# A change to a kernel

A Trainium2 kernel in raw Bass. Each change is traced through the code before it is run; then its result is given, and at the end why.

## The inputs

The reference program's inputs, by name, type and shape:

~~~text
x: float32 [1, 1024, 128]
ctx_1024: float32 [1, 6404, 128]
mask_BxSxS2_bk1: bool [1, 1024, 6404]
L0_xattn_Wq: float32 [128, 128]
L0_xattn_bq: float32 [128]
L0_xattn_Wk: float32 [128, 128]
L0_xattn_bk: float32 [128]
L0_xattn_Wv: float32 [128, 128]
L0_xattn_bv: float32 [128]
L0_xattn_Wo: float32 [128, 128]
L0_xattn_bo: float32 [128]
L0_ffn_gate_w: float32 [8, 128]
L0_ffn_w1: float32 [512, 8, 128]
L0_ffn_b1: float32 [8, 512]
L0_ffn_w2: float32 [128, 8, 512]
L0_ffn_b2: float32 [8, 128]
~~~

## The kernel

This version passes the check below. Parts that the changes do not touch are left out, as marked.

~~~python
import concourse.bass as bass
from concourse import mybir
from contextlib import ExitStack
F32 = mybir.dt.float32
BF16 = mybir.dt.bfloat16
U8 = mybir.dt.uint8
U16 = mybir.dt.uint16
I32 = mybir.dt.int32
ACT = mybir.ActivationFunctionType
ALU = mybir.AluOpType
AX = mybir.AxisListType
P = 128
S, D, H = 1024, 128, 16
HD = D // H
S2 = 6404
E, F = 8, 512
QT = S // P
FT = F // P
T = -(-S2 // P)
PAD = T * P - S2
KW = T * P
SCALE = float(HD) ** -0.5
BIG = 2.0 ** 100
# ... lines 24 to 29 stand in the diff
        def sb(name, shape, dt):
            return es.enter_context(nc.sbuf_tensor(name, shape, dt))
        def sem(name):
            return es.enter_context(nc.semaphore(name))
        kparts_dram = nc.dram_tensor("kparts_dram", (3, P, P), BF16, kind="Internal").ap()
        qparts_dram = nc.dram_tensor("qparts_dram", (3, P, S), BF16, kind="Internal").ap()
        mask_u8 = sb("mask_u8", [P, QT, KW], U8)
        ctx_sb = sb("ctx_sb", [P, T, D], F32)
        x_sb = sb("x_sb", [P, QT, D], F32)
        arenaA = sb("arenaA", [P, 4096], F32)
        arenaB = sb("arenaB", [P, 4, 1024], F32)
        qS = sb("qS", [P, H, S], BF16)
        arenaC = sb("arenaC", [P, 1664], F32)
        wT = sb("wT", [P, 4, D], F32)
# ... lines 44 to 46 left out
        w1T = sb("w1T", [P, E, FT, P], F32)
        w2T = sb("w2T", [P, E, FT, D], F32)
        brow = sb("brow", [1, 4, D], F32)
        ones = sb("ones", [P, 512], F32)
        ident = sb("ident", [P, P], F32)
        identb = sb("identb", [P, P], BF16)
        nbig = sb("nbig", [P, P], BF16)
        maskT = sb("maskT", [P, 2, S], BF16)
        stat = sb("stat", [P, 6, QT], F32)
        cbuf = sb("cbuf", [P, D], F32)
        cT = sb("cT", [P, P], F32)
        kres = sb("kres", [P, 2, P], F32)
        kparts = sb("kparts", [P, 3, P], BF16)
        knext = sb("knext", [P, H, P], BF16)
# ... lines 61 to 66 stand in the diff
        hot = sb("hot", [64, 64], F32)
        plan = sb("plan", [1, 72], I32)
        s2row = sb("s2row", [1, P], F32)
# ... lines 70 to 76 left out
        tmax = peak[:, 0:128].rearrange("p (h t) -> p h t", t=QT)
        rmax = peak[:, 768:896].rearrange("p (h t) -> p h t", t=QT)
        mres = peak[:, 128:384].rearrange("p (a k) -> p a k", a=2)
        mparts = peak[:, 384:576].bitcast(BF16).rearrange("p (c k) -> p c k", c=3)
        mpT = peak[:, 576:768].bitcast(BF16).rearrange("p (c k) -> p c k", c=3)
        xn = arenaA[:, 0:1024].rearrange("p (t d) -> p t d", d=D)
# ... lines 83 to 88 stand in the diff
        gate_raw = early[0:E, 1536:1664]
        b1_raw = early[0:E, 1664:2176]
# ... lines 91 to 97 stand in the diff
        x2 = after[:, 0:1024].rearrange("p (t d) -> p t d", d=D)
        xn2 = after[:, 1024:2048].rearrange("p (t d) -> p t d", d=D)
        x2T = after[:, 2048:3072]
        ctxq = after[:, 3072:4096].rearrange("p (t d) -> p t d", d=D)
        ctxqT = after[:, 4096:5120]
# ... lines 103 to 108 stand in the diff
        bank = es.enter_context(nc.psum_tensor("bank", [P, 8, 512], F32))
        maskT_ps = bank[:, 7, :].bitcast(BF16)
        b6 = bank[:, 6, :]
        names = ("x_in w_in row_in gate_in b1_in b2_in w1_in w2_in ctx_in ctxpad mask_in pad const ln "
                 "sqrt xnT_ps xT_sb q_ps q_sb qw qr qzero wt_ps wt_sb wtb_ps wtb_sb "
                 "and_ cs cs_ps cs_sb pl_ps pl_sb plan_ready act_ev pe_w acc0 "
# ... lines 115 to 122 stand in the diff
        def _(sp):
            sp.dma_start(x_sb[:, :, :], x.rearrange("a (p t) d -> p (a t) d", t=QT)).then_inc(s["x_in"], 16)
            for i, w in enumerate((Wq, Wk, Wv, Wo)):
# ... lines 126 to 131 stand in the diff
            sp.wait_ge(s["q_sb"], 4)
            sp.dma_start(qparts_dram.rearrange("c p q -> p c q"), qparts[:, :, :]).then_inc(s["qw"], 16)
            sp.wait_ge(s["qw"], 16)
            sp.wait_ge(s["qzero"], 1)
            for c in range(NC):
                sp.dma_start(qS[c * HD:(c + 1) * HD, :, :],
                             qparts_dram[c // 3, :, :].rearrange("(h d) q -> d h q", d=HD)).then_inc(s["qr"], 16)
            def key_rows(i, chain, written, read, copied):
                sp.wait_ge(chain, i * 4 + 4)
                sp.dma_start(kparts_dram.rearrange("c p k -> p c k"), kparts[:, :, :]).then_inc(written, 16)
                sp.wait_ge(written, i * 16 + 16)
                sp.sem_inc(s["sp_at"], 1)
                sp.wait_ge(copied, i + 1)
                for c in range(NC):
                    sp.dma_start(knext[c * HD:(c + 1) * HD, :, :],
                                 kparts_dram[c % 3, :, :].rearrange("(h d) k -> d h k", d=HD)).then_inc(read, 16)
# ... lines 148 to 171 stand in the diff
            nc.gpsimd.memset(ident[:, :], 0.0).then_inc(s["const"], 1)
            pool.wait_ge(s["const"], 1)
            nc.gpsimd.affine_select(out=ident[:, :], in_=ident[:, :], compare_op=ALU.not_equal, fill=1.0,
                                    base=0, pattern=[[-1, P]], channel_multiplier=1).then_inc(s["const"], 1)
            nc.gpsimd.memset(ones[:, :], 1.0).then_inc(s["const"], 1)
            nc.gpsimd.memset(s2row[:, :], float(S2)).then_inc(s["const"], 1)
            pool.wait_ge(s["const"], 4)
            nc.gpsimd.tensor_copy(identb[:, :], ident[:, :]).then_inc(s["const"], 1)
            nc.gpsimd.memset(nbig[:, :], 0.0).then_inc(s["const"], 1)
            nc.gpsimd.memset(tri[:, :], 1.0).then_inc(s["const"], 1)
            pool.wait_ge(s["const"], 7)
            nc.gpsimd.affine_select(out=nbig[:, :], in_=nbig[:, :], compare_op=ALU.not_equal, fill=-BIG,
                                    base=0, pattern=[[-1, P]], channel_multiplier=1).then_inc(s["const"], 1)
            nc.gpsimd.affine_select(out=tri[:, :], in_=tri[:, :], compare_op=ALU.is_gt, fill=0.0,
                                    base=0, pattern=[[1, 64]], channel_multiplier=-1).then_inc(s["const"], 1)
            nc.gpsimd.iota(iota_s[:, :], [[1, 64]], base=0, channel_multiplier=0,
                           allow_small_or_imprecise_dtypes=True).then_inc(s["const"], 1)
            nc.gpsimd.iota(iota_p[:, :], [[0, 1]], base=0, channel_multiplier=1,
                           allow_small_or_imprecise_dtypes=True).then_inc(s["const"], 1)
            nc.gpsimd.iota(iota_e[:, :], [[0, QT], [1, E]], base=0, channel_multiplier=0,
                           allow_small_or_imprecise_dtypes=True).then_inc(s["const"], 1)
            nc.gpsimd.memset(mask_u8[:, :, 0:PAD], 1).then_inc(s["pad"], 1)
            nc.gpsimd.memset(ctx_sb[:, 0, :], 0.0).then_inc(s["ctxpad"], 1)
            pool.wait_ge(s["ctxpad"], 1)
            pool.dma_start(ctx_sb[PAD:P, 0, :], ctx_in[0, 0:P - PAD, :]).then_inc(s["ctx_in"], 16)
            nc.gpsimd.memset(qS[64:P, :, :].bitcast(F32), 0.0).then_inc(s["qzero"], 1)
# ... lines 198 to 213 stand in the diff
                pool.wait_ge(ct, i + 1)
# ... lines 215 to 226 stand in the diff
            c = [0]
            def step(ins):
                c[0] += 1
                ins.then_inc(done, 1)
                dve.wait_ge(done, c[0])
            mean, var, root, inv, t1 = (stat[:, k, :] for k in range(5))
            step(nc.vector.tensor_reduce(mean, xin, axis=AX.X, op=ALU.add))
# ... lines 234 to 245 left out
        def parts3(dve, dst, src, res, chain, base):
            nc.vector.tensor_copy(dst[0], src).then_inc(chain, 1)
            dve.wait_ge(chain, base + 1)
            nc.vector.tensor_tensor(res[0], src, dst[0], ALU.subtract).then_inc(chain, 1)
            dve.wait_ge(chain, base + 2)
            nc.vector.tensor_copy(dst[1], res[0]).then_inc(chain, 1)
            dve.wait_ge(chain, base + 3)
            nc.vector.tensor_tensor(dst[2], res[0], dst[1], ALU.subtract).then_inc(chain, 1)
        @block.vector
        def _(dve):
            dve.wait_ge(s["x_in"], 16)
            layer_norm(dve, x_sb[:, :, :], xn, sq, s["ln"], s["sqrt"])
            for k in range(2):
                dve.wait_ge(s["xnT_ps"], k + 1)
                nc.vector.tensor_copy(xT[:, 512 * k:512 * k + 512], bank[:, k, :]).then_inc(s["xT_sb"], 1)
# ... lines 261 to 276 stand in the diff
                dve.wait_ge(s["and_"], c)
                nc.vector.tensor_tensor(av[:, :, 0:w], av[:, :, 0:w], av[:, :, w:2 * w], ALU.bitwise_and).then_inc(s["and_"], 1)
                c += 1
            dve.wait_ge(s["and_"], c)
            ab = and_acc[:, :].bitcast(U8).rearrange("p (t b) -> p t b", b=P)[:, :, 0:4]
            nc.vector.tensor_reduce(cnt4[:, :], ab, axis=AX.X, op=ALU.add).then_inc(s["pl_sb"], 1)
            dve.wait_ge(s["pl_ps"], 1)
            nc.vector.tensor_scalar(tcol[0:T, 0:1], b6[0:T, 0:1], 4.0 * P - 0.5, None, ALU.is_lt).then_inc(s["pl_sb"], 1)
            dve.wait_ge(s["pl_ps"], 2)
            nc.vector.tensor_copy(tcol[0:T, 1:2], b6[0:T, 1:2]).then_inc(s["pl_sb"], 1)
            dve.wait_ge(s["pl_sb"], 3)
# ... lines 288 to 295 stand in the diff
            dve.wait_ge(s["cs_ps"], 2)
            nc.vector.tensor_copy(vsrow[:, :], b6[0:1, 256:384]).then_inc(s["cs_sb"], 1)
# ... lines 298 to 341 stand in the diff
                key_parts(i, s["ct"], s["ctsb"], s["kv"], s["kch"])
            def key_copy(i):
                dve.wait_ge(s["kr"], i * 144 + 144)
                nc.vector.tensor_copy(kcur[:, :, :], knext[:, :, :]).then_inc(s["kc"], 1)
# ... lines 346 to 348 left out
            def value_copy():
                nc.vector.tensor_copy(vcur[:, :, 0:HD], b6[:, 2 * P:3 * P].rearrange("p (h d) -> p h d", d=HD)).then_inc(s["vc"], 1)
            def add(i, k):
                dve.wait_ge(s["pv"], i * 8 + k + 3)
                dve.wait_ge(s["ac"], i * 8 + k + 2)
# ... lines 354 to 360 stand in the diff
            value_copy()
            mask_copy(0)
            with dve.Fori(0, n) as i:
                for k in range(8):
                    if k >= 1:
                        add(i, k - 1)
# ... lines 367 to 370 left out
                    if k == 6:
                        dve.wait_ge(s["qk"], i * 16 + 16)
                        key_copy(i + 1)
                add(i, 7)
                value_copy()
            dve.wait_ge(s["ac"], n * 8 + 2)
            nc.vector.memset(stat[:, 5, :], 0.0).then_inc(s["fin_x"], 1)
            for hf in range(2):
# ... lines 379 to 385 stand in the diff
                if hf:
                    dve.wait_ge(s["u_dve"], 5)
                nc.vector.tensor_scalar(flag, U[:, :, HD], 0.0, None, ALU.is_equal).then_inc(s["u_dve"], 1)
                dve.wait_ge(s["u_dve"], c0 + 1)
                nc.vector.scalar_tensor_tensor(weight, flag, float(S2), U[:, :, HD], ALU.mult, ALU.add).then_inc(s["u_dve"], 1)
# ... lines 391 to 393 left out
                last.then_inc(s["u_dve"], 1)
                dve.wait_ge(s["u_dve"], c0 + 3)
                nc.vector.tensor_tensor(cq, tmp, U[:, :, 0:HD], ALU.add)
                nc.vector.reciprocal(inv, weight).then_inc(s["u_dve"], 1)
                dve.wait_ge(s["u_dve"], c0 + 4)
                nc.vector.tensor_tensor(cq, cq, over(inv), ALU.mult).then_inc(s["u_dve"], 1)
# ... lines 400 to 438 left out
            for k in range(2):
                dve.wait_ge(s["gT_ps"], k + 1)
                nc.vector.tensor_copy(epi_e[:, 512 * k:512 * k + 512], bank[0:E, k, :]).then_inc(s["gT_sb"], 1)
            dve.wait_ge(s["b2ps"], 1)
            nc.vector.tensor_tensor(x2, x2, bank[:, 2:4, :].rearrange("p a (t d) -> p (a t) d", d=D), ALU.add).then_inc(s["yacc"], 1)
            for e in range(E):
                for t in range(QT):
                    dve.wait_ge(s["yps"], e * QT + t + 1)
                    dve.wait_ge(s["yacc"], max(1, (e - 1) * QT + t + 2))
                    last = nc.vector.scalar_tensor_tensor(x2[:, t, :], bank[:, 6 + t % 2, 0:P], ge[9][:, t, e:e + 1], x2[:, t, :],
                                                          ALU.mult, ALU.add).then_inc(s["yacc"], 1)
        @block.scalar
        def _(act):
            act.wait_ge(s["ln"], 6)
            nc.scalar.activation(stat[:, 2, :], stat[:, 1, :], ACT.Sqrt).then_inc(s["sqrt"], 1)
            act.wait_ge(s["wt_ps"], 1)
            nc.scalar.activation(wT[:, :, :], bank[:, 4, :].rearrange("p (a b) -> p a b", a=4), ACT.Copy).then_inc(s["wt_sb"], 1)
# ... lines 456 to 465 stand in the diff
            with act.Fori(0, n) as i:
                for u in range(16):
                    act.wait_ge(s["qk"], i * 16 + u + 1)
# ... lines 469 to 476 stand in the diff
                for k in range(2 * FT):
                    c = e * 2 * FT + k
                    act.wait_ge(s["hps"], c + 1)
                    if e >= 2 and k == 0:
                        act.wait_ge(s["yps"], (e - 1) * QT)
                    nc.scalar.activation(hT[:, e % 2, k // 2, 512 * (k % 2):512 * (k % 2) + 512], bank[:, 4 + c % 2, :],
                                         ACT.Gelu_apprx_tanh, bias=b1T[:, k // 2, e:e + 1]).then_inc(s["hact"], 1)
        @block.tensor
        def _(pe):
            mm = nc.tensor.matmul
            pe.wait_ge(s["const"], 12)
# ... lines 488 to 498 left out
            for k in range(2):
                pe.wait_ge(s["xT_sb"], k + 1)
                mm(bank[:, 2 + k, :], wT[:, 0, :], xT[:, 512 * k:512 * k + 512], start=True, stop=False)
                last = mm(bank[:, 2 + k, :], brow[0:1, 0, :], ones[0:1, :], start=False, stop=True)
            last.then_inc(s["q_ps"], 1)
            pe.wait_ge(s["gate_in"], 16)
            pe.wait_ge(s["b1_in"], 16)
            last = nc.tensor.transpose(bank[:, 5, 0:E], gate_raw[:, :], ident[0:E, 0:E])
            for a in range(FT):
# ... lines 508 to 523 stand in the diff
            mm(b6[0:T, 1:2], tri[0:T, 0:T], tcol[0:T, 0:1], start=True, stop=True).then_inc(s["pl_ps"], 1)
# ... lines 525 to 530 stand in the diff
            mm(b6[0:1, 256:384], csT[:, :], wT[:, 2, :], start=True, stop=True).then_inc(s["cs_ps"], 1)
            pe.wait_ge(s["cs_sb"], 3)
            mm(b6[:, 384:512], ones[0:1, 0:P], vsrow[0:1, :], start=True, stop=False)
            mm(b6[:, 384:512], s2row[0:1, :], brow[0:1, 2, :], start=False, stop=True).then_inc(s["cs_ps"], 1)
            pe.wait_ge(s["cs_sb"], 4)
            pe.wait_ge(s["plan_ready"], 1)
            pe.wait_ge(s["pl_sb"], 5)
            n = pe.value_load(plan[0:1, 64:65], min_val=1, max_val=T)
            def project(i, cb, ct, ctsb, kv, values):
                pe.wait_ge(cb, i + 1)
                nc.tensor.transpose(b6[:, 0:P], cbuf[:, :], ident[:, :]).then_inc(ct, 1)
                pe.wait_ge(ctsb, i + 1)
                mm(b6[:, P:2 * P], wT[:, 1, :], cT[:, :], start=True, stop=False)
                last = mm(b6[:, P:2 * P], brow[0:1, 1, :], ones[0:1, 0:P], start=False, stop=True)
                if values:
                    mm(b6[:, 2 * P:3 * P], cT[:, :], wT[:, 2, :], start=True, stop=False)
# ... lines 547 to 578 stand in the diff
            def scores(i, u, ui, tile_of):
                pe.wait_ge(s["ex"], i * 16 + ui + 1)
                kk = u // 2
                for a in range(2):
# ... lines 583 to 585 left out
                    last = mm(o, kcur[:, h, :], qS[:, h, cols], start=False, stop=True)
                last.then_inc(s["qk"], 1)
            def mask_turn(i):
                pe.wait_ge(s["mb"], i + 1)
                for t in range(QT):
                    last = nc.tensor.transpose(maskT_ps[:, t * P:(t + 1) * P], mbf[:, t, :], identb[:, :])
# ... lines 592 to 598 stand in the diff
            scores(0, 1, 1, 0)
            with pe.Fori(0, n) as i:
                for k in range(8):
# ... lines 602 to 607 left out
                    pe.wait_ge(s["ac"], i * 8 + k + 1)
                    if k == 0:
                        pe.wait_ge(s["vc"], i + 1)
                    for j in range(4):
                        last = mm(bank[32 * j:32 * j + 32, 4 + k % 2, :], vcur[:, 4 * (k // 2) + j, :],
                                  arenaB[:, (2 * k + j // 2) % 4, 512 * (j % 2):512 * (j % 2) + 512], start=True, stop=True,
                                  tile_position=(0, 32 * j))
                    last.then_inc(s["pv"], 1)
                    if k == 1:
# ... lines 617 to 622 stand in the diff
                for t in range(4):
                    for gg in range(4):
                        q = (4 * hf + t) * P
                        last = nc.tensor.transpose(bank[:, 4 * hf + t, gg * P:(gg + 1) * P], accU[:, gg, q:q + P], ident[:, :])
                last.then_inc(s["u_ps"], 1)
            for t in range(QT):
                pe.wait_ge(s["u_dve"], 5 * (t // 4) + 5)
# ... lines 630 to 641 stand in the diff
                if t % 4 == 3:
                    last.then_inc(s["x2T_ps"], 1)
            pe.wait_ge(s["x2T_sb"], 2)
            for t in range(QT):
                last = mm(bank[:, 2, t * E:(t + 1) * E], x2T[:, t * P:(t + 1) * P], gateT[:, :], start=True, stop=True)
            last.then_inc(s["lg"], 1)
            def up(e):
                for k in range(2 * FT):
                    c = e * 2 * FT + k
                    if c >= 2:
                        pe.wait_ge(s["hact"], c - 1)
                    mm(bank[:, 4 + c % 2, :], w1T[:, e, k // 2, :], x2T[:, 512 * (k % 2):512 * (k % 2) + 512],
                       start=True, stop=True).then_inc(s["hps"], 1)
# ... lines 655 to 696 left out
~~~

## The check

Each version is built for the chip and then run in the instruction-level simulator with its race detector on. The run must end, and the outputs must be finite and agree with the reference within bounds. A version can fail by a data race, a semaphore race, a deadlock, NaN or inf, wrong values, a read of memory that it has not written, or a refusal by the build. The simulator fills memory that was never written with NaN and refuses most reads of bytes that still belong to an earlier tile.

## Change 1, to the kernel above

~~~diff
--- before.py
+++ after.py
@@ -24,6 +24,9 @@
 EPS = 1e-5
 GATE_STEPS = 18
 NC = 9
+CHUNKS = -(-T // 4)
+BOUND = 40.0
+CTX_CUTS = [(1, 12), (12, 24), (24, 36), (36, T)]
 SHIFT_ROW = 96
 def build(nc, x, ctx_in, mask, Wq, bq, Wk, bk, Wv, bv, Wo, bo, gate_w, w1, b1, w2, b2, out):
     with ExitStack() as es:
@@ -61,6 +64,9 @@
         vcur = sb("vcur", [P, H, 32], F32)
         cnt4 = sb("cnt4", [P, T], F32)
         tcol = sb("tcol", [64, 4], F32)
+        headsel = sb("headsel", [P, H], F32)
+        norms = sb("norms", [H, 24], F32)
+        bound = sb("bound", [1, 4], F32)
         tri = sb("tri", [64, 64], F32)
         iota_s = sb("iota_s", [64, 64], F32)
         iota_p = sb("iota_p", [64, 1], F32)
@@ -83,6 +89,7 @@
         sq = arenaA[:, 1024:2048].rearrange("p (t d) -> p t d", d=D)
         qres = [arenaA[:, 1024:2048]]
         qparts = arenaA[:, 2048:3584].bitcast(BF16).rearrange("p (c q) -> p c q", c=3)
+        ctx_cT = w2T[:, :, :, :].rearrange("p e a d -> p (e a d)")[:, 0:1024].rearrange("p (b k) -> p b k", b=2)
         early = w2T[:, :, :, :].rearrange("p e a d -> p (e a d)")
         xT = early[:, 0:1024]
         wraw = early[:, 1024:1536].rearrange("p (a d) -> p a d", a=4)
@@ -91,7 +98,7 @@
         and_acc = arenaC[:, 0:KW // 4].bitcast(I32)
         kcur = arenaC[:, 0:1024].bitcast(BF16).rearrange("p (h k) -> p h k", h=H)
         mbf = arenaC[:, 1024:1536].bitcast(BF16).rearrange("p (t k) -> p t k", t=QT)
-        w2raw = arenaA[:, :].rearrange("p (e f) -> p e f", e=E)
+        w2raw = qS[:, 0:8, :].rearrange("p h q -> p (h q)").bitcast(F32).rearrange("p (e f) -> p e f", e=E)
         accU = arenaA[:, :].rearrange("p (g q) -> p g q", g=4)
         w1raw = arenaB[:, :, :].rearrange("p a (e d) -> p a e d", e=E)
         after = ctx_sb[:, :, :].rearrange("p t d -> p (t d)")
@@ -103,6 +110,7 @@
         sq2 = after[:, 5120:6144].rearrange("p (t d) -> p t d", d=D)
         g = after[:, 5120:5888].rearrange("p (a b) -> p a b", a=12)
         epi_e = after[0:E, 3072:4096]
+        squares = early[:, 2176:3200].rearrange("p (b k) -> p b k", b=2)
         hT = mask_u8[:, :, :].rearrange("p t k -> p (t k)").bitcast(F32)[:, 0:8192].rearrange(
             "p (b t q) -> p b t q", b=2, t=FT)
         maskw = mask_u8[:, :, :].bitcast(I32)
@@ -115,8 +123,9 @@
                  "m_cb m_ct m_ctsb m_kv m_kch m_kw m_kr m_kc m_mb m_qk m_red m_max m_fin m_finT m_finsb shift "
                  "cb ct ctsb kv kch kw kr kc vc mb mt mc qk ex pv ac "
                  "u_ps u_dve cq_ps cq_sb at_ps x2s ln2 sqrt2 x2T_ps x2T_sb lg gt gtexp gT_ps gT_sb "
-                 "hps hact yps yacc b2ps moe outs kinit vinit fin_x sp_at pool_at").split()
+                 "hps hact yps yacc b2ps moe outs kinit vinit fin_x sp_at pool_at dve_at pe_at hs qn_ps qn kn_ps kn bd bd_ps bd_sqrt bd_row kones sqr cc_ps cc_sb kk_ps qk_end").split()
         s = {n: sem(n) for n in names}
+        ctx_in_s = [sem(f"ctx_in{k}") for k in range(len(CTX_CUTS))]
         mask_in = [sem(f"mask_in{t}") for t in range(QT)]
         block = es.enter_context(nc.Block())
         @block.sync
@@ -126,6 +135,9 @@
                 sp.dma_start(wraw[:, i, :], w).then_inc(s["w_in"], 16)
             for i, b in enumerate((bq, bk, bv, bo)):
                 sp.dma_start(brow[0:1, i, :], b.rearrange("(a n) -> a n", a=1)).then_inc(s["row_in"], 16)
+            c = ctx_in[0, P - PAD:S2, :].rearrange("(t p) d -> p t d", p=P)
+            for k, (t0, t1) in enumerate(CTX_CUTS):
+                sp.dma_start(ctx_sb[:, t0:t1, :], c[:, t0 - 1:t1 - 1, :]).then_inc(ctx_in_s[k], 16)
             m = mask.rearrange("a (p t) k -> p (a t) k", t=QT)
             for t in range(QT):
                 sp.dma_start(mask_u8[:, t, PAD:KW], m[:, t, :]).then_inc(mask_in[t], 16)
@@ -148,24 +160,30 @@
             sp.wait_ge(s["plan_ready"], 1)
             n = sp.value_load(plan[0:1, 64:65], min_val=1, max_val=T)
             sp.wait_ge(s["kinit"], 1)
-            with sp.Fori(0, n + 1) as i:
-                key_rows(i, s["m_kch"], s["m_kw"], s["m_kr"], s["m_kc"])
-            sp.wait_ge(s["m_kr"], n * 144 + 144)
-            sp.sem_inc(s["sp_at"], 1)
-            for c in range(3):
-                sp.wait_ge(s["m_finsb"], 1)
-                sp.dma_start(qS[SHIFT_ROW + c:SHIFT_ROW + c + 1, :, :].rearrange("a h (t q) -> a (h t) q", q=P),
-                             mpT[:, c, :]).then_inc(s["shift"], 16)
+            general = sp.value_load(plan[0:1, 65:66], min_val=0, max_val=1)
+            with sp.If(general):
+                with sp.Fori(0, n + 1) as i:
+                    key_rows(i, s["m_kch"], s["m_kw"], s["m_kr"], s["m_kc"])
+                sp.wait_ge(s["m_kr"], n * 144 + 144)
+                sp.sem_inc(s["sp_at"], 1)
+                for c in range(3):
+                    sp.wait_ge(s["m_finsb"], 1)
+                    sp.dma_start(qS[SHIFT_ROW + 1 + c:SHIFT_ROW + 2 + c, :, :].rearrange("a h (t q) -> a (h t) q", q=P),
+                                 mpT[:, c, :]).then_inc(s["shift"], 16)
             with sp.Fori(0, n + 1) as i:
                 key_rows(i, s["kch"], s["kw"], s["kr"], s["kc"])
+            sp.wait_ge(s["ac"], n * 8 + 2)
+            sp.sem_inc(s["sp_at"], 1)
+            sp.wait_ge(s["vc"], n + 1)
+            sp.sem_inc(s["sp_at"], 1)
+            sp.wait_ge(s["qk_end"], 1)
+            sp.dma_start(w1raw, w1.rearrange("(a p) e d -> p a e d", p=P)).then_inc(s["w1_in"], 16)
+            sp.dma_start(w2raw, w2).then_inc(s["w2_in"], 16)
             sp.wait_ge(s["yacc"], E * QT + 1)
             sp.dma_start(out.rearrange("a (p t) d -> p (a t) d", t=QT), x2).then_inc(s["outs"], 16)
             sp.wait_ge(s["outs"], 16)
         @block.gpsimd
         def _(pool):
-            pool.dma_start(ctx_sb[:, 1:T, :], ctx_in[0, S2 - (T - 1) * P:S2, :].rearrange("(t p) d -> p t d", p=P)
-                           ).then_inc(s["ctx_in"], 16)
-            pool.dma_start(w1raw, w1.rearrange("(a p) e d -> p a e d", p=P)).then_inc(s["w1_in"], 16)
             pool.dma_start(gate_raw[:, :], gate_w).then_inc(s["gate_in"], 16)
             pool.dma_start(b1_raw[:, :], b1).then_inc(s["b1_in"], 16)
             pool.dma_start(b2_sb[:, :], b2).then_inc(s["b2_in"], 16)
@@ -198,16 +216,14 @@
             pool.wait_ge(s["qzero"], 1)
             nc.gpsimd.memset(knext[64:P, :, :].bitcast(F32), 0.0).then_inc(s["qzero"], 1)
             pool.wait_ge(s["qzero"], 2)
-            nc.gpsimd.memset(knext[SHIFT_ROW:SHIFT_ROW + 3, :, :], 1.0).then_inc(s["kinit"], 1)
-            pool.wait_ge(s["kinit"], 1)
+            nc.gpsimd.memset(knext[SHIFT_ROW:SHIFT_ROW + 4, :, :], 1.0).then_inc(s["kones"], 1)
+            pool.wait_ge(s["kones"], 1)
+            nc.gpsimd.memset(qS[SHIFT_ROW:SHIFT_ROW + 1, :, :], 1.0).then_inc(s["qzero"], 1)
+            pool.wait_ge(s["qzero"], 3)
             nc.gpsimd.memset(vcur[:, :, :], 0.0).then_inc(s["qzero"], 1)
-            pool.wait_ge(s["qzero"], 3)
+            pool.wait_ge(s["qzero"], 4)
             nc.gpsimd.memset(vcur[:, :, HD:HD + 1], 1.0).then_inc(s["vinit"], 1)
-            pool.wait_ge(s["wtb_sb"], 8)
-            pool.wait_ge(s["qw"], 16)
-            pool.dma_start(w2raw, w2.rearrange("d e f -> d e f")).then_inc(s["w2_in"], 16)
             pool.wait_ge(s["plan_ready"], 1)
-            pool.wait_ge(s["ctx_in"], 32)
             n = pool.value_load(plan[0:1, 64:65], min_val=1, max_val=T)
             def tile_in(i, cb, ct, mb, mask_used, per_tile):
                 tile = pool.value_load(plan[0:1, bass.ds(i, 1)], min_val=0, max_val=T - 1)
@@ -215,12 +231,14 @@
                 nc.gpsimd.tensor_copy(cbuf[:, :], ctx_sb[:, bass.ds(tile, 1), :].rearrange("p a d -> p (a d)")).then_inc(cb, 1)
                 pool.wait_ge(mask_used, i * per_tile + 1)
                 nc.gpsimd.tensor_copy(mbf[:, :, :], mask_u8[:, :, bass.ds(tile * P, P)]).then_inc(mb, 1)
-            with pool.Fori(0, n + 1) as i:
-                tile_in(i, s["m_cb"], s["m_ct"], s["m_mb"], s["m_qk"], 16)
-            pool.wait_ge(s["m_ct"], n + 2)
-            pool.sem_inc(s["pool_at"], 1)
-            pool.wait_ge(s["m_mb"], n + 1)
-            pool.sem_inc(s["pool_at"], 1)
+            general = pool.value_load(plan[0:1, 65:66], min_val=0, max_val=1)
+            with pool.If(general):
+                with pool.Fori(0, n + 1) as i:
+                    tile_in(i, s["m_cb"], s["m_ct"], s["m_mb"], s["m_qk"], 16)
+                pool.wait_ge(s["m_ct"], n + 2)
+                pool.sem_inc(s["pool_at"], 1)
+                pool.wait_ge(s["m_mb"], n + 1)
+                pool.sem_inc(s["pool_at"], 1)
             with pool.Fori(0, n + 1) as i:
                 tile_in(i, s["cb"], s["ct"], s["mb"], s["mt"], 1)
         def layer_norm(dve, xin, xout, scratch, done, sqrt_done):
@@ -261,16 +279,30 @@
             dve.wait_ge(s["q_ps"], 1)
             qp = bank[:, 2:4, :].rearrange("p a b -> p (a b)")
             parts3(dve, [qparts[:, k, :] for k in range(3)], qp, [qres[0]], s["q_sb"], 0)
+            dve.wait_ge(s["const"], 12)
+            nc.vector.tensor_reduce(headsel[:, :], ident[:, :].rearrange("p (h d) -> p h d", d=HD), axis=AX.X, op=ALU.add).then_inc(s["hs"], 1)
+            dve.wait_ge(s["qn_ps"], 1)
+            nc.vector.tensor_reduce(norms[:, 16:18], bank[0:H, 6:8, :], axis=AX.X, op=ALU.max).then_inc(s["qn"], 1)
+            def key_norms(c):
+                dve.wait_ge(s["kn_ps"], c + 1)
+                nc.vector.tensor_reduce(norms[:, c:c + 1], bank[0:H, 2 + c % 2, 0:min(512, KW - 512 * c)], axis=AX.X, op=ALU.max).then_inc(s["kn"], 1)
             dve.wait_ge(s["pad"], 1)
             dve.wait_ge(mask_in[0], 16)
             for t in range(1, QT):
                 dve.wait_ge(mask_in[t], 16)
                 if t > 1:
                     dve.wait_ge(s["and_"], t - 1)
+                for k in range(2 * t - 2, 2 * t if t < QT - 1 else CHUNKS):
+                    key_norms(k)
                 nc.vector.tensor_tensor(and_acc[:, :], maskw[:, 0, :] if t == 1 else and_acc[:, :], maskw[:, t, :],
                                         ALU.bitwise_and).then_inc(s["and_"], 1)
             c = QT - 1
             w = P // 4
+            dve.wait_ge(s["kn"], CHUNKS)
+            nc.vector.tensor_reduce(norms[:, 18:19], norms[:, 0:CHUNKS], axis=AX.X, op=ALU.max).then_inc(s["bd"], 1)
+            nc.vector.tensor_reduce(norms[:, 19:20], norms[:, 16:18], axis=AX.X, op=ALU.max).then_inc(s["bd"], 1)
+            dve.wait_ge(s["bd"], 2)
+            nc.vector.tensor_tensor(norms[:, 20:21], norms[:, 18:19], norms[:, 19:20], ALU.mult).then_inc(s["bd"], 1)
             av = and_acc[:, :].rearrange("p (t w) -> p t w", w=w)
             while w > 1:
                 w //= 2
@@ -288,8 +320,14 @@
             nc.vector.tensor_scalar(hot[0:T, :], iota_s[0:T, :], tcol[0:T, 1:2], tcol[0:T, 0:1], ALU.is_equal, ALU.mult).then_inc(s["pl_sb"], 1)
             dve.wait_ge(s["pl_ps"], 3)
             nc.vector.tensor_copy(plan[0:1, 0:64], b6[0:1, 64:128]).then_inc(s["pl_sb"], 1)
-            nc.vector.tensor_scalar(plan[0:1, 64:65], b6[0:1, 128:129], 1.0, None, ALU.max).then_inc(s["plan_ready"], 1)
-            dve.wait_ge(s["ctx_in"], 32)
+            nc.vector.tensor_scalar(plan[0:1, 64:65], b6[0:1, 128:129], 1.0, None, ALU.max).then_inc(s["pl_sb"], 1)
+            dve.wait_ge(s["bd_ps"], 1)
+            nc.vector.tensor_reduce(bound[:, 0:1], bank[0:1, 4, 0:H], axis=AX.X, op=ALU.max).then_inc(s["bd"], 1)
+            dve.wait_ge(s["bd_sqrt"], 1)
+            nc.vector.tensor_scalar(bound[:, 2:3], bound[:, 1:2], BOUND / SCALE, None, ALU.is_le).then_inc(s["bd"], 1)
+            dve.wait_ge(s["bd"], 5)
+            nc.vector.tensor_scalar(plan[0:1, 65:66], bound[:, 2:3], -1.0, 1.0, ALU.mult, ALU.add).then_inc(s["bd"], 1)
+            nc.vector.scalar_tensor_tensor(bound[:, 3:4], bound[:, 1:2], -1.0, bound[:, 2:3], ALU.mult, ALU.mult).then_inc(s["plan_ready"], 1)
             nc.vector.tensor_reduce(csum[:, :], ctx_sb[:, :, :].rearrange("p t d -> p d t"), axis=AX.X, op=ALU.add).then_inc(s["cs_sb"], 1)
             dve.wait_ge(s["cs_ps"], 1)
             nc.vector.tensor_copy(csT[:, :], b6[:, 200:201]).then_inc(s["cs_sb"], 1)
@@ -298,44 +336,50 @@
             dve.wait_ge(s["cs_ps"], 3)
             nc.vector.tensor_copy(vsumB[:, :], b6[:, 384:512]).then_inc(s["cs_sb"], 1)
             dve.wait_ge(s["plan_ready"], 1)
+            dve.wait_ge(s["bd_row"], 1)
+            dve.wait_ge(s["kones"], 1)
+            nc.vector.tensor_copy(knext[SHIFT_ROW:SHIFT_ROW + 1, :, :].rearrange("p h k -> p (h k)"), bank[SHIFT_ROW:SHIFT_ROW + 1, 7, 0:1].broadcast_to([1, H * P])).then_inc(s["kinit"], 1)
             n = dve.value_load(plan[0:1, 64:65], min_val=1, max_val=T)
-            nc.vector.memset(rmax[:, :, :], -4.0 * BIG).then_inc(s["m_max"], 1)
             def key_parts(i, ct, ctsb, kv, kch):
                 dve.wait_ge(ct, i + 2)
                 nc.vector.tensor_copy(cT[:, :], b6[:, 0:P]).then_inc(ctsb, 1)
                 dve.wait_ge(kv, i + 1)
                 parts3(dve, [kparts[:, k, :] for k in range(3)], b6[:, P:2 * P], [kres[:, 0, :]], kch, i * 4)
-            dve.sem_inc(s["m_kc"], 1)
-            dve.sem_inc(s["m_red"], 2)
-            def key_parts_max(i):
-                key_parts(i, s["m_ct"], s["m_ctsb"], s["m_kv"], s["m_kch"])
-            key_parts_max(0)
-            with dve.Fori(0, n) as i:
-                dve.wait_ge(s["m_kr"], i * 144 + 144)
-                dve.wait_ge(s["m_qk"], i * 16 + 1)
-                nc.vector.tensor_copy(kcur[:, :, :], knext[:, :, :]).then_inc(s["m_kc"], 1)
-                for u in range(16):
-                    t, hh = u // 2, u % 2
-                    dve.wait_ge(s["m_qk"], i * 16 + u + 2)
-                    if u == 0:
-                        dve.wait_ge(s["m_max"], i + 1)
-                    nc.vector.tensor_reduce(tmax[:, 8 * hh:8 * hh + 8, t], bank[:, 2 * hh:2 * hh + 2, :].rearrange("p a (h k) -> p (a h) k", k=P),
-                                            axis=AX.X, op=ALU.max).then_inc(s["m_red"], 1)
-                    if u == 3:
-                        dve.wait_ge(s["m_kw"], i * 16 + 16)
-                        key_parts_max(i + 1)
-                dve.wait_ge(s["m_red"], i * 16 + 18)
-                nc.vector.tensor_tensor(rmax[:, :, :], rmax[:, :, :], tmax[:, :, :], ALU.max).then_inc(s["m_max"], 1)
-            dve.wait_ge(s["m_max"], n + 1)
-            m2 = rmax[:, :, :].rearrange("p h t -> p (h t)")
-            nc.vector.tensor_scalar(mres[:, 0, :], m2, -BIG / 4, -1.0, ALU.max, ALU.mult).then_inc(s["m_fin"], 1)
-            dve.wait_ge(s["m_fin"], 1)
-            parts3(dve, [mparts[:, k, :] for k in range(3)], mres[:, 0, :], [mres[:, 1, :]], s["m_fin"], 1)
-            dve.wait_ge(s["m_finT"], 1)
-            nc.vector.tensor_copy(mpT[:, :, :], bank[:, 0, 0:192].bitcast(BF16).rearrange("p (c q) -> p c q", c=3)).then_inc(s["m_finsb"], 1)
-            dve.wait_ge(s["m_kr"], n * 144 + 144)
-            dve.wait_ge(s["shift"], 48)
-            dve.wait_ge(s["wtb_ps"], 16)
+            general = dve.value_load(plan[0:1, 65:66], min_val=0, max_val=1)
+            with dve.If(general):
+                nc.vector.memset(rmax[:, :, :], -4.0 * BIG).then_inc(s["m_max"], 1)
+                dve.sem_inc(s["m_kc"], 1)
+                dve.sem_inc(s["m_red"], 2)
+                def key_parts_max(i):
+                    key_parts(i, s["m_ct"], s["m_ctsb"], s["m_kv"], s["m_kch"])
+                key_parts_max(0)
+                with dve.Fori(0, n) as i:
+                    dve.wait_ge(s["m_kr"], i * 144 + 144)
+                    dve.wait_ge(s["m_qk"], i * 16 + 1)
+                    nc.vector.tensor_copy(kcur[:, :, :], knext[:, :, :]).then_inc(s["m_kc"], 1)
+                    for u in range(16):
+                        t, hh = u // 2, u % 2
+                        dve.wait_ge(s["m_qk"], i * 16 + u + 2)
+                        if u == 0:
+                            dve.wait_ge(s["m_max"], i + 1)
+                        nc.vector.tensor_reduce(tmax[:, 8 * hh:8 * hh + 8, t], bank[:, 2 * hh:2 * hh + 2, :].rearrange("p a (h k) -> p (a h) k", k=P),
+                                                axis=AX.X, op=ALU.max).then_inc(s["m_red"], 1)
+                        if u == 3:
+                            dve.wait_ge(s["m_kw"], i * 16 + 16)
+                            key_parts_max(i + 1)
+                    dve.wait_ge(s["m_red"], i * 16 + 18)
+                    nc.vector.tensor_tensor(rmax[:, :, :], rmax[:, :, :], tmax[:, :, :], ALU.max).then_inc(s["m_max"], 1)
+                dve.wait_ge(s["m_max"], n + 1)
+                m2 = rmax[:, :, :].rearrange("p h t -> p (h t)")
+                nc.vector.tensor_scalar(mres[:, 0, :], m2, -BIG / 4, -1.0, ALU.max, ALU.mult).then_inc(s["m_fin"], 1)
+                dve.wait_ge(s["m_fin"], 1)
+                parts3(dve, [mparts[:, k, :] for k in range(3)], mres[:, 0, :], [mres[:, 1, :]], s["m_fin"], 1)
+                dve.wait_ge(s["m_finT"], 1)
+                nc.vector.tensor_copy(mpT[:, :, :], bank[:, 0, 0:192].bitcast(BF16).rearrange("p (c q) -> p c q", c=3)).then_inc(s["m_finsb"], 1)
+                dve.wait_ge(s["m_kr"], n * 144 + 144)
+                dve.wait_ge(s["shift"], 48)
+                dve.wait_ge(s["m_kw"], n * 16 + 16)
+                dve.sem_inc(s["dve_at"], 1)
             nc.vector.memset(arenaA[:, :], 0.0).then_inc(s["ac"], 1)
             dve.sem_inc(s["kc"], 1)
             def parts(i):
@@ -354,7 +398,6 @@
                 a = accU[:, k // 2, 512 * (k % 2):512 * (k % 2) + 512]
                 nc.vector.tensor_tensor(a, bank[:, 4 + k % 2, :], a, ALU.add).then_inc(s["ac"], 1)
             dve.sem_inc(s["ac"], 1)
-            dve.wait_ge(s["m_kw"], n * 16 + 16)
             parts(0)
             key_copy(0)
             dve.wait_ge(s["vinit"], 1)
@@ -379,7 +422,7 @@
                 dve.wait_ge(s["u_ps"], hf + 1)
                 U = bank[:, 4 * hf:4 * hf + 4, :].rearrange("p t (k c) -> p (t k) c", c=32)
                 c0 = 5 * hf
-                flag, weight, inv, tmp = (arenaB[:, 2 + (k == 3), 64 * (k % 3):64 * (k % 3) + (512 if k == 3 else 64)] for k in range(4))
+                flag, weight, inv, tmp = (after[:, 5120 + 64 * k:5120 + 64 * k + (512 if k == 3 else 64)] for k in range(4))
                 cq = ctxq[:, 4 * hf:4 * hf + 4, :].rearrange("p t (h c) -> p (t h) c", c=HD)
                 tmp = tmp.rearrange("p (k c) -> p k c", c=HD)
                 over = lambda a: a.rearrange("p (k a) -> p k a", a=1).broadcast_to([P, 64, HD])
@@ -456,10 +499,24 @@
             act.wait_ge(s["wt_ps"], 2)
             nc.scalar.activation(gateT[:, :], bank[:, 5, 0:E], ACT.Copy).then_inc(s["wt_sb"], 1)
             nc.scalar.activation(b1T[:, :, :], bank[:, 5, 64:64 + FT * E].rearrange("p (a e) -> p a e", a=FT), ACT.Copy).then_inc(s["wt_sb"], 1)
-            for k in range(16):
-                act.wait_ge(s["wtb_ps"], k + 1)
-                dst = w1T[:, k % 8, :, :] if k < 8 else w2T[:, k - 8, :, :]
-                nc.scalar.activation(dst, bank[:, 4 + k % 2, :].rearrange("p (a b) -> p a b", a=FT), ACT.Copy).then_inc(s["wtb_sb"], 1)
+            act.wait_ge(s["q_sb"], 2)
+            for k in range(2):
+                nc.scalar.activation(squares[:, k, :], bank[:, 2 + k, :], ACT.Square).then_inc(s["sqr"], 1)
+            for c in range(CHUNKS + 1):
+                if c < CHUNKS:
+                    w = min(512, KW - 512 * c)
+                    act.wait_ge(s["cc_ps"], c + 1)
+                    nc.scalar.activation(ctx_cT[:, c % 2, 0:w], bank[:, c % 2, 0:w], ACT.Copy).then_inc(s["cc_sb"], 1)
+                if c >= 1:
+                    w = min(512, KW - 512 * (c - 1))
+                    act.wait_ge(s["kk_ps"], c)
+                    if c < 3:
+                        act.wait_ge(s["qn_ps"], 1)
+                    else:
+                        act.wait_ge(s["kn_ps"], c - 2)
+                    nc.scalar.activation(squares[:, (c - 1) % 2, 0:w], bank[:, 6 + (c - 1) % 2, 0:w], ACT.Square).then_inc(s["sqr"], 1)
+            act.wait_ge(s["bd"], 4)
+            nc.scalar.activation(bound[:, 1:2], bound[:, 0:1], ACT.Sqrt, scale=1.01).then_inc(s["bd_sqrt"], 1)
             act.wait_ge(s["plan_ready"], 1)
             n = act.value_load(plan[0:1, 64:65], min_val=1, max_val=T)
             act.sem_inc(s["ex"], 2)
@@ -469,8 +526,13 @@
                     act.wait_ge(s["pv"], i * 8 + u // 2 + 1)
                     nc.scalar.activation(arenaB[:, u % 4, :], bank[:, 2 * (u % 2):2 * (u % 2) + 2, :].rearrange("p a b -> p (a b)"),
                                          ACT.Exp, scale=SCALE).then_inc(s["ex"], 1)
-            act.wait_ge(s["ln2"], 6)
-            nc.scalar.activation(stat[:, 2, :], stat[:, 1, :], ACT.Sqrt).then_inc(s["sqrt2"], 1)
+            for k in range(16):
+                act.wait_ge(s["wtb_ps"], k + 1)
+                dst = w1T[:, k % 8, :, :] if k < 8 else w2T[:, k - 8, :, :]
+                nc.scalar.activation(dst, bank[:, 6 + k % 2, :].rearrange("p (a b) -> p a b", a=FT), ACT.Copy).then_inc(s["wtb_sb"], 1)
+                if k == 7:
+                    act.wait_ge(s["ln2"], 6)
+                    nc.scalar.activation(stat[:, 2, :], stat[:, 1, :], ACT.Sqrt).then_inc(s["sqrt2"], 1)
             act.wait_ge(s["gt"], 2)
             nc.scalar.activation(g[:, 1, :], g[:, 0, :], ACT.Exp).then_inc(s["gtexp"], 1)
             for e in range(E):
@@ -508,16 +570,39 @@
                 last = nc.tensor.transpose(bank[:, 5, 64 + a * E:64 + (a + 1) * E], b1_raw[:, a * P:(a + 1) * P], ident[0:E, 0:E])
             last.then_inc(s["wt_ps"], 1)
             pe.wait_ge(s["wt_sb"], 3)
-            pe.wait_ge(s["w1_in"], 16)
-            for k in range(16):
-                if k >= 2:
-                    pe.wait_ge(s["wtb_sb"], k - 1)
-                if k == 8:
-                    pe.wait_ge(s["w2_in"], 16)
-                for a in range(FT):
-                    src = w1raw[:, a, k, :] if k < 8 else w2raw[:, k - 8, a * P:(a + 1) * P]
-                    last = nc.tensor.transpose(bank[:, 4 + k % 2, a * P:(a + 1) * P], src, ident[:, :])
-                last.then_inc(s["wtb_ps"], 1)
+            pe.wait_ge(s["hs"], 1)
+            for k in range(2):
+                pe.wait_ge(s["sqr"], k + 1)
+                last = mm(bank[0:H, 6 + k, :], headsel[:, :], squares[:, k, :], start=True, stop=True)
+            last.then_inc(s["qn_ps"], 1)
+            pe.wait_ge(s["qn"], 1)
+            pe.wait_ge(s["q_sb"], 4)
+            pe.wait_ge(s["ctx_in"], 16)
+            cuts = {t0: k for k, (t0, _) in enumerate(CTX_CUTS)}
+            for c in range(CHUNKS + 2):
+                if c < CHUNKS:
+                    tiles = range(4 * c, min(4 * c + 4, T))
+                    if c >= 2:
+                        pe.wait_ge(s["cc_sb"], c - 1)
+                    for t in tiles:
+                        if t in cuts:
+                            pe.wait_ge(ctx_in_s[cuts[t]], 16)
+                        last = nc.tensor.transpose(bank[:, c % 2, (t - 4 * c) * P:(t - 4 * c + 1) * P], ctx_sb[:, t, :], ident[:, :])
+                    last.then_inc(s["cc_ps"], 1)
+                if 1 <= c <= CHUNKS:
+                    w = min(512, KW - 512 * (c - 1))
+                    pe.wait_ge(s["cc_sb"], c)
+                    if c >= 3:
+                        pe.wait_ge(s["sqr"], c)
+                    mm(bank[:, 6 + (c - 1) % 2, 0:w], wT[:, 1, :], ctx_cT[:, (c - 1) % 2, 0:w], start=True, stop=False)
+                    mm(bank[:, 6 + (c - 1) % 2, 0:w], brow[0:1, 1, :], ones[0:1, 0:w], start=False, stop=True).then_inc(s["kk_ps"], 1)
+                if c >= 2:
+                    w = min(512, KW - 512 * (c - 2))
+                    pe.wait_ge(s["sqr"], c + 1)
+                    if c >= 4:
+                        pe.wait_ge(s["kn"], c - 3)
+                    mm(bank[0:H, 2 + (c - 2) % 2, 0:w], headsel[:, :], squares[:, (c - 2) % 2, 0:w], start=True, stop=True).then_inc(s["kn_ps"], 1)
+            pe.wait_ge(s["sqr"], CHUNKS + 2)
             pe.wait_ge(s["pl_sb"], 1)
             mm(b6[0:T, 0:1], cnt4[:, :], ones[:, 0:1], start=True, stop=True).then_inc(s["pl_ps"], 1)
             pe.wait_ge(s["pl_sb"], 2)
@@ -525,6 +610,10 @@
             pe.wait_ge(s["pl_sb"], 4)
             mm(b6[0:1, 64:128], iota_p[0:T, :], hot[0:T, :], start=True, stop=True)
             mm(b6[0:1, 128:129], tcol[0:T, 0:1], ones[0:T, 0:1], start=True, stop=True).then_inc(s["pl_ps"], 1)
+            pe.wait_ge(s["bd"], 3)
+            mm(bank[0:1, 4, 0:H], norms[:, 20:21], ident[0:H, 0:H], start=True, stop=True).then_inc(s["bd_ps"], 1)
+            pe.wait_ge(s["plan_ready"], 1)
+            mm(bank[:, 7, 0:1], ones[0:1, 0:P], bound[0:1, 3:4], start=True, stop=True).then_inc(s["bd_row"], 1)
             pe.wait_ge(s["cs_sb"], 1)
             mm(b6[:, 200:201], csum[:, :], ones[:, 0:1], start=True, stop=True).then_inc(s["cs_ps"], 1)
             pe.wait_ge(s["cs_sb"], 2)
@@ -547,32 +636,36 @@
                     last = mm(b6[:, 2 * P:3 * P], ones[0:1, 0:P], brow[0:1, 2, :], start=False, stop=True)
                 last.then_inc(kv, 1)
             pe.wait_ge(s["qr"], 16 * NC)
-            pe.wait_ge(s["qzero"], 1)
-            pe.sem_inc(s["m_ct"], 1)
-            pe.sem_inc(s["m_qk"], 1)
-            project(0, s["m_cb"], s["m_ct"], s["m_ctsb"], s["m_kv"], False)
-            with pe.Fori(0, n) as i:
-                pe.wait_ge(s["m_kc"], i + 2)
-                pe.wait_ge(s["m_mb"], i + 1)
-                for u in range(16):
-                    t, hh = u // 2, u % 2
-                    pe.wait_ge(s["m_red"], i * 16 + u + 1)
-                    for a in range(2):
-                        o = bank[:, 2 * hh + a, :]
-                        mm(o, nbig[:, :], mbf[:, t, :].rearrange("p (a k) -> p a k", a=1).broadcast_to([P, 4, P]), start=True, stop=False)
-                        for b in range(4):
-                            h = 8 * hh + 4 * a + b
-                            last = mm(o[:, b * P:(b + 1) * P], qS[:, h, t * P:(t + 1) * P], kcur[:, h, :], start=False, stop=(b == 3))
-                    last.then_inc(s["m_qk"], 1)
-                    if u == 3:
-                        pe.wait_ge(s["m_kch"], i * 4 + 4)
-                        project(i + 1, s["m_cb"], s["m_ct"], s["m_ctsb"], s["m_kv"], False)
-            pe.wait_ge(s["m_fin"], 5)
-            pt = bank[:, 0, 0:192].bitcast(BF16)
-            for c in range(3):
-                last = nc.tensor.transpose(pt[:, c * P:(c + 1) * P], mparts[:, c, :], identb[:, :])
-            last.then_inc(s["m_finT"], 1)
-            pe.wait_ge(s["m_kch"], n * 4 + 4)
+            pe.wait_ge(s["qzero"], 4)
+            general = pe.value_load(plan[0:1, 65:66], min_val=0, max_val=1)
+            with pe.If(general):
+                pe.sem_inc(s["m_ct"], 1)
+                pe.sem_inc(s["m_qk"], 1)
+                project(0, s["m_cb"], s["m_ct"], s["m_ctsb"], s["m_kv"], False)
+                with pe.Fori(0, n) as i:
+                    pe.wait_ge(s["m_kc"], i + 2)
+                    pe.wait_ge(s["m_mb"], i + 1)
+                    for u in range(16):
+                        t, hh = u // 2, u % 2
+                        pe.wait_ge(s["m_red"], i * 16 + u + 1)
+                        for a in range(2):
+                            o = bank[:, 2 * hh + a, :]
+                            mm(o, nbig[:, :], mbf[:, t, :].rearrange("p (a k) -> p a k", a=1).broadcast_to([P, 4, P]), start=True, stop=False)
+                            for b in range(4):
+                                h = 8 * hh + 4 * a + b
+                                last = mm(o[:, b * P:(b + 1) * P], qS[:, h, t * P:(t + 1) * P], kcur[:, h, :], start=False, stop=(b == 3))
+                        last.then_inc(s["m_qk"], 1)
+                        if u == 3:
+                            pe.wait_ge(s["m_kch"], i * 4 + 4)
+                            project(i + 1, s["m_cb"], s["m_ct"], s["m_ctsb"], s["m_kv"], False)
+                pe.wait_ge(s["m_fin"], 5)
+                pt = bank[:, 0, 0:192].bitcast(BF16)
+                for c in range(3):
+                    last = nc.tensor.transpose(pt[:, c * P:(c + 1) * P], mparts[:, c, :], identb[:, :])
+                last.then_inc(s["m_finT"], 1)
+                pe.wait_ge(s["m_kch"], n * 4 + 4)
+                pe.wait_ge(s["shift"], 48)
+                pe.sem_inc(s["pe_at"], 1)
             pe.sem_inc(s["ct"], 1)
             pe.sem_inc(s["pv"], 2)
             pe.sem_inc(s["mt"], 1)
@@ -592,7 +685,6 @@
                 last.then_inc(s["mt"], 1)
             project(0, s["cb"], s["ct"], s["ctsb"], s["kv"], True)
             mask_turn(0)
-            pe.wait_ge(s["shift"], 48)
             pe.wait_ge(s["kc"], 2)
             pe.wait_ge(s["mc"], 1)
             scores(0, 0, 0, 0)
@@ -617,6 +709,7 @@
                         pe.wait_ge(s["kch"], i * 4 + 4)
                         project(i + 1, s["cb"], s["ct"], s["ctsb"], s["kv"], True)
                         mask_turn(i + 1)
+            nc.tensor.matmul(b6[0:1, 508:509], ones[0:1, 0:1], ones[0:1, 0:1], start=True, stop=True).then_inc(s["qk_end"], 1)
             pe.wait_ge(s["ac"], n * 8 + 2)
             pe.wait_ge(s["vc"], n + 1)
             for hf in range(2):
@@ -630,12 +723,26 @@
                 last = nc.tensor.transpose(bank[:, t // 4, (t % 4) * P:(t % 4 + 1) * P], ctxq[:, t, :], ident[:, :])
                 if t % 4 == 3:
                     last.then_inc(s["cq_ps"], 1)
+            def expert_weights():
+                pe.wait_ge(s["w1_in"], 16)
+                for k in range(16):
+                    if k >= 2:
+                        pe.wait_ge(s["wtb_sb"], k - 1)
+                    if k == 0:
+                        pe.wait_ge(s["u_dve"], 10)
+                    if k == 8:
+                        pe.wait_ge(s["w2_in"], 16)
+                    for a in range(FT):
+                        src = w1raw[:, a, k, :] if k < 8 else w2raw[:, k - 8, a * P:(a + 1) * P]
+                        last = nc.tensor.transpose(bank[:, 6 + k % 2, a * P:(a + 1) * P], src, ident[:, :])
+                    last.then_inc(s["wtb_ps"], 1)
             for t in range(QT):
                 pe.wait_ge(s["cq_sb"], t // 4 + 1)
                 o = bank[:, 2 + t // 4, (t % 4) * P:(t % 4 + 1) * P]
                 mm(o, ctxqT[:, t * P:(t + 1) * P], wT[:, 3, :], start=True, stop=False)
                 last = mm(o, ones[0:1, 0:P], brow[0:1, 3, :], start=False, stop=True)
             last.then_inc(s["at_ps"], 1)
+            expert_weights()
             pe.wait_ge(s["ln2"], 12)
             for t in range(QT):
                 last = nc.tensor.transpose(bank[:, t // 4, (t % 4) * P:(t % 4 + 1) * P], xn2[:, t, :], ident[:, :])
~~~

### Trace

1. Hunks in order.
 - Constants: T = 51, PAD = 124, KW = 6528, CHUNKS = 13, four context cuts.
 - SBUF: `headsel`, `norms`, `bound` added; `ctx_cT` (0:1024) and `squares` (2176:3200) alias w2T; `w2raw` moves from arenaA to qS.
 - Semaphores: about twenty new names, `ctx_in_s`.
 - SP: context load in four DMAs; max pass under `If(general)`; w1 and w2 loads moved to the end of attention.
 - Pool: context, w1 and w2 loads removed with the waits on `wtb_sb`, `qw`, `ctx_in`; `kones`, a ones row in qS; If.
 - DVE: head selector, norm reductions, bound, row 96 of knext, If; waits on `wtb_ps` 16 and `ctx_in` 32 dropped; epilogue scratch moves to `after[:, 5120:...]`.
 - ACT: squares and context copies through banks 0-3 and 6-7; expert-weight copies moved late.
 - PE: norm pipeline, bound matmuls, If, `qk_end` matmul in b6, expert weights late on banks 6/7.

2. Context loads. `c = ctx_in[0, P - PAD:S2, :]` starts at row 4 and holds 6400 rows, or 50 tiles; cuts 1..51 cover tiles 1 to 50. Tile 0 is `memset`, then the Pool DMA into partitions 124-127. PE waits `ctx_in` 16 and each `ctx_in_s`. Do `csum` and the Pool tile copies still follow the loads without their own waits? DVE waits `kn` 13, whose `kn_ps` increments come from PE after all four cuts; Pool waits `plan_ready`, which DVE gives after that. Closed.

3. Norm pipeline, first trips. q squares wait `q_sb` 2, after both DVE reads of banks 2/3, and give `sqr` 1, 2. PE writes banks 6/7 and gives `qn_ps`; DVE reduces [16, 2, 512] into two columns and gives `qn`, on which PE waits. c = 0: transposes into bank 0. c = 1: bank 1, then key matmul of chunk 0 into bank 6 after `cc_sb` 1. c = 2: bank 0 again after `cc_sb` 1; chunk 1 in bank 7; norm of chunk 0 into bank 2 after `sqr` 3.

4. Middle trip c = 6. Bank 0 waits `cc_sb` 5 (chunk 4 copied). Chunk 5 to bank 7 waits `sqr` 6, that is 2 + chunks 0..3, so chunk 3's square has left bank 7. Norm of chunk 4 waits `sqr` 7 and `kn` 3 (chunk 2 has left bank 2... chunk 2 shares bank 2 with chunk 4). ACT's overwrite of `ctx_cT` slot 0 with chunk 6 follows its `kk_ps` 5 wait in the trip before; its square of chunk 5 waits `kn_ps` 4, chunk 3. All counts meet.

5. Last trips. c = 12 has tiles 48..50, width 384 = 6528 - 6144. c = 14 runs only the norm of chunk 12 and waits `sqr` 15 = CHUNKS + 2. DVE handles chunks 0..11 at t = 1..6 and chunk 12 at t = 7. No engine waits on a later step of another: masks come from DMAs issued before any SP wait. No deadlock here.

6. Bound. `bd` counts are 1, 2, 3 for norms, 4 for the maximum, 5 for the flag, 6 for plan[65]. ACT's root waits 4; DVE waits `bd_sqrt` and `bd` 5 before reading `bound`. `plan[0:1, 64:65]` now raises `pl_sb` to 6 and `plan_ready` comes from the last op. DVE is strict FIFO, so the earlier plan writes precede it at the queue; the Trainium skill's Vector page warns about same-engine reads without a semaphore, but these readers all wait on `plan_ready`. Nothing found that forces a fault.

7. Shift row. knext rows 96-99 are set to 1.0 (`kones`), then DVE overwrites row 96 from bank 7, partition 96 to partition 96. qS row 96 is 1.0; rows 97-99 stay zero unless general. The same bf16 shift reaches each key, so it cancels in the normalisation. SP waits `kinit` before knext DMAs. Closes on values.

8. arenaA. Who still reads it when `nc.vector.memset(arenaA[:, :], 0.0)` runs? `qparts` is arenaA columns 2048:3584, and SP reads it by `sp.dma_start(qparts_dram..., qparts[:, :, :]).then_inc(s["qw"], 16)`. Formerly DVE waited `wtb_ps` 16; the w2 transposes waited `w2_in`, and Pool issued that load only after `qw` 16. That chain is removed.

9. The replacement chain, with general = 0. Before the memset DVE waits `cs_ps` 3, `plan_ready`, `bd_row`, `kones`. PE waits `qr` 16*NC only after the `bd_row` and `cs_ps` matmuls. Pool's `kones` follows `qzero` 2 only. The mask and context DMAs were issued by SP before its `q_sb` 4 wait. No path leads from `qw` to the memset. With general = 1, `m_kr` does lead from SP after `qw`, so the hole is on the fast path. The DMA read and the DVE write of the same bytes are unordered there.

10. `qk_end`. After its loop PE issues `nc.tensor.matmul(b6[0:1, 508:509], ...)` with no wait in front. The last `pv` increment, i*8 + 10, releases DVE's `add(i, 7)`, after which DVE runs `value_copy()`, reading `b6[:, 2 * P:3 * P]`. PE waits `vc` n + 1 only after the new matmul. So bank 6, quadrant 0, is written by PE while nothing orders it against DVE's read of the same bank.

11. Do the columns save it? They are disjoint, 508 against 256..383. The Trainium skill on PSUM states that a TensorE write and a VectorE read collide by bank and 32-partition quadrant even at disjoint columns. This hole is open on both values of `general`. Whether the two overlap depends on timing: DVE performs an addition first, so the small matmul may finish earlier, but no semaphore says so.

12. Late weights. w1 into arenaB waits `ac` n*8 + 2, `vc` n + 1 and `qk_end`; the exp tiles are consumed by then. w2 into qS[:, 0:8] is 8192 bf16, or 4096 fp32 per partition, equal to E*F, and `qk_end` follows all score reads. The flag/weight scratch left arenaB for `after`, so w1 does not hit it. Banks 6/7 wait `u_dve` 10. ACT's `ln2` wait at k = 7 depends on `at_ps`, issued before `expert_weights()`. No cycle.

13. Weighing. Values, counts and shapes hold. Two orders are missing: the arenaA memset against the `qparts` DMA (met first, when the bound is small enough to skip the max pass), and the bank 6 matmul against `value_copy` (on either path). Both are unordered accesses, so a data race is the forecast; the remaining doubt is whether the checked input takes the fast path and whether bank sharing at disjoint columns is counted.

Verdict before the run: it fails with a data race (chance of passing: 14 in 100).

### Result

The version failed with a data race.

~~~text
RaceCondition: Single-core race (core 0)
WRITE(arenaA) without proper synchronization with prior op READ(arenaA) that updates qw to 16, but this WRITE only waited on qw >= 0. The prior op is SDMA packets on HWDGE queue of SP (qSPDynamicHW) engines 0,1,2,3,4,5,6,7,8,9,10,11,12,13,14,15 (#21 on engine 0).
Prior Instruction I-74 :  SP DMACopy wait:S[q_sb]>=4 out=[dt.bfloat16@qparts_dram_set:[[1024, 128], [131072, 3], [1, 1024]]] in=[dt.bfloat16@arenaA_set+4096:[[8192, 128], [1024, 3], [1, 1024]]] queue=qSPDynamicHW mode=Copy oob_is_err=True cce_op=AluOpType.bypass single_packet=False ant_dge_precooked=True  update:S[qw]+=16
Current Instruction I-657 : DVE Memset out=[dt.float32@arenaA_set:[[4096, 128], [1, 4096]]] mode=Const constant=0  update:S[ac]++1
~~~

## Trying a fix

Steps 8 and 9: `I-74` is SP's `qparts` read, raising `qw` to 16; `I-657` is the `arenaA` memset, having waited only `qw >= 0`. A `qw` 16 wait on DVE is missing. Steps 10 and 11's bank 6 hole needs the `vc` wait before `qk_end`.

~~~diff
--- before.py
+++ after.py
@@ -381,4 +381,5 @@
                 dve.wait_ge(s["m_kw"], n * 16 + 16)
                 dve.sem_inc(s["dve_at"], 1)
+            dve.wait_ge(s["qw"], 16)
             nc.vector.memset(arenaA[:, :], 0.0).then_inc(s["ac"], 1)
             dve.sem_inc(s["kc"], 1)
@@ -710,7 +711,7 @@
                         project(i + 1, s["cb"], s["ct"], s["ctsb"], s["kv"], True)
                         mask_turn(i + 1)
-            nc.tensor.matmul(b6[0:1, 508:509], ones[0:1, 0:1], ones[0:1, 0:1], start=True, stop=True).then_inc(s["qk_end"], 1)
             pe.wait_ge(s["ac"], n * 8 + 2)
             pe.wait_ge(s["vc"], n + 1)
+            nc.tensor.matmul(b6[0:1, 508:509], ones[0:1, 0:1], ones[0:1, 0:1], start=True, stop=True).then_inc(s["qk_end"], 1)
             for hf in range(2):
                 for t in range(4):
~~~

`qw` reaches 16 only when the sole `qparts` DMA has finished, and SP issues it after `q_sb` 4, which DVE gave earlier, so the new wait orders the memset and cannot deadlock. DVE reaches `ac` n*8 + 2 and `vc` n + 1 without `qk_end`, so moving the matmul closes no cycle. The remaining risk is a later race hidden by this one, in the epilogue or the moved expert weights, whose lines are partly left out. Chance of passing: 80 in 100.

The patched version passed the check.

The run confirms that the patched version passes the check; it was not run on a chip. The `qw` wait cures the reported race; when `general` is 1 it repeats an order already given through `m_kr`. The second hunk was not tested alone, so the bank 6 fault and its mend are not proven. A `qw` wait on PE before the `bd_row` matmul would also serve.

## Why change 1 failed

The deciding rule is in the Trainium skill's DMA page: only the full completion increment shows that a DMA has finished. Before the change, that order reached DVE by the `w2_in` wait behind `wtb_ps`, and by waits of the max pass such as the `m_kr` wait, which DVE then made on every run. The change removed the first and put the max pass under `If(general)`, so with `general` at 0 none of them is left.

On a chip a late DMA could store zeros as query parts. The norm pipeline gives it much time, so a wrong run is possible rather than certain (not run).

The trace in hindsight. The forecast of a data race was right, and steps 8 and 9 decided it.

The doubt in step 13 about whether the input skips the max pass is likely settled, because the general path would have been ordered through `m_kr`.

The second fault, in steps 10 and 11, is not settled by a run: the failing run stopped at `arenaA`, and the patched version mends both places at once. The closing of step 12 on `ln2` rests partly on epilogue lines left out.

To carry over. When a change deletes a block or puts a pass under a branch, list each wait it carried and recheck, on the path that skips it, every buffer reused afterwards. Before an engine overwrites bytes that a DMA reads, lead a chain of waits from that DMA's full completion increment to the overwrite, whichever branch is taken.
